# A change to a kernel

A Trainium2 kernel in raw Bass. Each change is traced through the code before it is run; then its result is given, and at the end why.

## The inputs

From the reference program:

~~~python
kernel_name = 'mk_gnn_preln_d4_gnn_r16_704b61'
~~~

The reference program's inputs, by name, type and shape:

~~~text
x: float32 [512, 512]
src: int32 [16384]
dst: int32 [16384]
edge_type_2: int32 [16384]
edge_weight: float32 [16384]
node_vec1: float32 [512, 1]
L0_gnn_W_gcn: float32 [2, 512, 512]
L0_gnn_b_gcn: float32 [2, 512]
L0_gnn_W_mlp: float32 [2, 512, 512]
L0_gnn_b_mlp: float32 [2, 512]
L1_gnn_f_w1: float32 [64, 16]
L1_gnn_f_b1: float32 [16]
L1_gnn_f_w2: float32 [16, 16]
L1_gnn_f_b2: float32 [16]
L1_gnn_s1_w: float32 [4, 16, 512]
L1_gnn_s1_b: float32 [4, 512]
L1_gnn_b1_w: float32 [4, 16, 512]
L1_gnn_b1_b: float32 [4, 512]
L1_gnn_wq: float32 [4, 512, 512]
L1_gnn_bq: float32 [4, 512]
L1_gnn_wk: float32 [4, 512, 512]
L1_gnn_bk: float32 [4, 512]
L1_gnn_wv: float32 [4, 512, 512]
L1_gnn_bv: float32 [4, 512]
L1_gnn_wo: float32 [4, 512, 512]
L1_gnn_bo: float32 [4, 512]
L1_gnn_s2_w: float32 [4, 16, 512]
L1_gnn_s2_b: float32 [4, 512]
L1_gnn_b2_w: float32 [4, 16, 512]
L1_gnn_b2_b: float32 [4, 512]
L1_gnn_m_w1: float32 [4, 512, 512]
L1_gnn_m_b1: float32 [4, 512]
L1_gnn_m_w2: float32 [4, 512, 512]
L1_gnn_m_b2: float32 [4, 512]
L2_gnn_W: float32 [512, 512]
L2_gnn_b: float32 [512]
L2_gnn_diffusion_weights: float32 [4]
L3_gnn_basis1: float32 [30, 512, 512]
L3_gnn_att1: float32 [2, 30]
L3_gnn_gate_w1: float32 [2, 512, 1]
L3_gnn_root1: float32 [512, 512]
L3_gnn_bias1: float32 [512]
L3_gnn_basis2: float32 [30, 512, 512]
L3_gnn_att2: float32 [2, 30]
L3_gnn_gate_w2: float32 [2, 512, 1]
L3_gnn_root2: float32 [512, 512]
L3_gnn_bias2: float32 [512]
~~~

## The kernel

This version passes the check below. Parts that the changes do not touch are left out, as marked.

~~~python
from contextlib import ExitStack
import concourse.bass as bass
from concourse import mybir
ALU = mybir.AluOpType
ACT = mybir.ActivationFunctionType
AX = mybir.AxisListType
F32 = mybir.dt.float32
F32R = mybir.dt.float32r
I32 = mybir.dt.int32
I16 = mybir.dt.int16
U8 = mybir.dt.uint8
P = 128
NODES = 512
D = 512
NT = NODES // P
# ... lines 16 to 23 stand in the diff
FREQS = 32
# ... lines 25 to 30 stand in the diff
SCALE = DH ** -0.5
# ... lines 32 to 34 left out
class Tiles:
    def __init__(self, names, base, banks=RING):
        self.at = {n: j for j, n in enumerate(names)}
        self.base, self.n, self.banks = base, len(names), banks
        self.end = base + len(names)
    def bank(self, name):
        return self.at[name] % self.banks
def l1_order():
# ... lines 43 to 52 left out
    o += [("o", 0)] + ln("b", 0) + [("o", 1)] + ln("b", 1) + [("Tb", 0), ("o", 2)] + ln("b", 2)
# ... lines 54 to 67 stand in the diff
        order1 = l1_order()
        n1 = Tiles(order1, cnt.end)
        assert n1.n % RING == 0
        PER = n1.n
        n2 = Tiles([("T", t) for t in range(4)] + [("A", k, t) for k in range(STEPS + 1) for t in range(4)],
# ... lines 73 to 83 left out
        hi2, e = highs([n for n in n2.at if n[0] == "T" or n[1] < STEPS], HI1 + BLOCKS * PERH)
# ... lines 85 to 91 stand in the diff
        sel = sb("sel", [P, 7, P], F32R)
        stk = sb("stk", [P, NODES], F32R)
# ... lines 94 to 112 left out
        gwh = sb("gwh", [P, 2, KT, 2], F32R)
# ... lines 114 to 119 stand in the diff
        cg = ExitStack()
        craw = sb("craw", [P, 2, D], ctx=cg)
        cond = sb("cond", [P, 4, D], F32R, ctx=cg)
        braw = sb("braw", [P, D], ctx=cg)
        brow = sb("brow", [P, D], F32R, ctx=cg)
# ... lines 125 to 130 stand in the diff
        efl = sb("efl", [P, 3, P], ctx=ec2)
        srcT = sb("srcT", [P, ET], ctx=ec2)
# ... lines 133 to 146 stand in the diff
        rnd = sb("rnd", [2 * FREQS, NODES], ctx=ec2)
# ... lines 148 to 156 left out
        An_l = sb("An_l", [P, NT, NODES], F32R, ctx=ec)
# ... lines 158 to 164 stand in the diff
        diag = sb("diag", [P, NT, P], ctx=ec)
# ... lines 166 to 177 left out
        oT_h = sb("oT_h", [P, HEADS, NODES], F32R, ctx=c1)
# ... lines 179 to 185 stand in the diff
        cg.close()
# ... lines 187 to 195 left out
        c3 = ExitStack()
        Z_h = sb("Z_h", [P, 2, NT, D], F32R, ctx=c3)
        Z_l = sb("Z_l", [P, 2, NT, D], F32R, ctx=c3)
        C_h = sb("C_h", [P, 2, NT, NODES], F32R, ctx=c3)
        C_l = sb("C_l", [P, 2, NT, NODES], F32R, ctx=c3)
# ... lines 201 to 203 left out
        y3 = sb("y3", [P, NT, D], ctx=c3y)
# ... lines 205 to 213 stand in the diff
        small_loaded = sem("small_loaded")
        x_loaded = sem("x_loaded")
        edges_loaded = sem("edges_loaded")
        tile_ready = sem("tile_ready")
        tile_taken = sem("tile_taken")
# ... lines 219 to 232 stand in the diff
        deg_step = sem("deg_step")
# ... lines 234 to 237 left out
        weight_loaded = [sem(f"weight_loaded{s}") for s in range(2)]
        weight_hi = sem("weight_hi")
        weight_lo = sem("weight_lo")
# ... lines 241 to 254 left out
        braw_loaded = sem("braw_loaded")
        brow_hi = sem("brow_hi")
        brow_ready = sem("brow_ready")
# ... lines 258 to 262 left out
        c_hi = sem("c_hi")
        c_ready = sem("c_ready")
# ... lines 265 to 268 left out
        def rows(ap):
            return ap.rearrange("(t p) n -> p t n", p=P)
        W1 = 4
        W2 = W1 + 6 * BLOCKS
        W3 = W2 + 1
        slot = lambda w: (w + 2) % 3
        def last_use(w):
            if w < W1:
                return n0.base + n0.at[(("U", "H")[w % 2], w // 2, 3)]
            if w < W2:
                i, j = divmod(w - W1, 6)
                return n1.base + i * PER + n1.at[(("v", "q", "k", "o", "M", "X")[j], 3)]
            if w == W2:
# ... lines 282 to 299 stand in the diff
                sp.dma_start(dst, src, allow_slow_non_contiguous=True).then_inc(small_loaded, 16)
# ... lines 301 to 317 left out
            def load_cond(b, n, ready):
                if ready is not None:
                    sp.wait_ge(cond_ready, ready)
                for k in range(2):
                    w_, b_ = l1[("s", "b")[k] + f"{n + 1}_w"], l1[("s", "b")[k] + f"{n + 1}_b"]
                    for g in range(3):
                        sp.dma_start(craw[32 * g:32 * g + COND, k, :],
                                     w_[bass.ds(b, 1)].rearrange("a c d -> (a c) d")).then_inc(cond_loaded, 16)
                    sp.dma_start(craw[96:98, k, :], b_[bass.ds(b, 1)].broadcast_to([2, D])).then_inc(cond_loaded, 16)
# ... lines 327 to 382 stand in the diff
            sp.wait_ge(out_stored, 16 * NT)
        @block.gpsimd
        def _(pool):
            g = nc.gpsimd
            for clear in (bias_raw, fw2, cb, craw, braw, ones, half, zero_l, minus_low, minus_loww, ident, quarter):
                v = clear[:].bitcast(F32) if clear is zero_l else clear[:]
                last = g.memset(v, 1.0 if clear is ones else -0.5 if clear is half else 0.0)
# ... lines 390 to 404 left out
            g.affine_select(out=ident[:], in_=ident[:], compare_op=ALU.not_equal, fill=1.0, base=0,
                            pattern=[[-1, P]], channel_multiplier=1)
# ... lines 407 to 412 stand in the diff
            g.iota(freq[FREQS:2 * FREQS, :], [[0, 1]], base=1, channel_multiplier=1, allow_small_or_imprecise_dtypes=True
# ... lines 414 to 445 left out
            for w in range(W3 + 3, W3 + 6):
                low_weight(w, slot(w), w % 2)
# ... lines 448 to 460 stand in the diff
                act.wait_ge(tile_ready, base + (T.at[name] + 1))
                src = bank(T, name)
# ... lines 463 to 468 stand in the diff
            a.activation(whiT[:], ring[:, pre.bank("tab"), 3 * P:4 * P], ACT.Copy).then_inc(whi_ready, 1)
            act.wait_ge(tile_taken, pre.base + pre.at["z1"] + 1)
# ... lines 471 to 480 stand in the diff
            for m in range(NT):
                act.wait_ge(deg_step, 7 + m)
                a.activation(An_h[:, m, :], Araw[:, m, :], ACT.Copy).then_inc(deg_act, 1)
            for l in range(2):
# ... lines 485 to 491 left out
                for t in range(NT):
# ... lines 493 to 496 left out
                    if l == 0:
                        act.wait_ge(leaky_ready, t + 1)
                        a.activation(hb_h[1][:, t, :], hv[:, t % 2, :], ACT.Copy).then_inc(hi_ready, 1)
# ... lines 500 to 511 stand in the diff
                    for j in range(NT):
                        act.wait_ge(tile_taken, after(("s", h, j)))
# ... lines 514 to 538 left out
                hwi(6, after(("o", NT - 1)))
# ... lines 540 to 545 stand in the diff
            for t in range(NT):
                high(n2, n2.base, ("A", 0, t), cur_h[:, 0, t, :])
            hw(W3 + 2)
            for k in range(1, STEPS):
# ... lines 550 to 557 stand in the diff
                act.wait_ge(tile_ready, n3.base + n3.at[("g", l)] + 1)
                a.activation(ge[:], ring[:, n3.bank(("g", l)), 0:2 * NT], ACT.Exp, scale=-1.0).then_inc(gate_exp, 1)
                act.wait_ge(gate_step, l + 1)
                for r in range(2):
                    for t in range(NT):
                        high(n3, n3.base, ("Z", l, r, t), Z_h[:, r, t, :], ACT.Identity,
                             scale=gate[:, 2 * t + r:2 * t + r + 1])
# ... lines 565 to 571 left out
        def _(dve):
            v = nc.vector
            def f(ap):
                return ap.bitcast(F32)
            def bank(T, name):
                return ring[:, T.bank(name), :]
            def ready(T, base, name):
                dve.wait_ge(tile_ready, base + (T.at[name] + 1))
            def taken(T, base, name):
                dve.wait_ge(tile_taken, base + (T.at[name] + 1))
# ... lines 582 to 610 left out
            dve.wait_ge(sel_step, 3)
# ... lines 612 to 617 stand in the diff
            dve.wait_ge(sel_step, 6)
            v.scalar_tensor_tensor(bias_rows[:], f(bias_rows[:]), minus_odd[:], bias_raw[:], ALU.mult, ALU.add).then_inc(sel_step, 1)
# ... lines 620 to 626 left out
            v.tensor_tensor(noise[:], noise[:], rnd[:], ALU.subtract).then_inc(emb_step, 1)
            dve.wait_ge(whi_ready, 1)
# ... lines 629 to 637 stand in the diff
            v.tensor_scalar(sil[0][:], sil[0][:], 1.0, None, ALU.add).then_inc(emb_step, 1)
# ... lines 639 to 643 left out
            v.tensor_scalar(xn_c := macc[:, 0, 0:NODES], bank(pre, "z2"), cb[:], None, ALU.add).then_inc(tile_taken, 1)
# ... lines 645 to 648 left out
            def split_cond(n, count):
# ... lines 650 to 652 left out
                v.scalar_tensor_tensor(cond[:, 2 * n:2 * n + 2, :], f(cond[:, 2 * n:2 * n + 2, :]), minus_loww[:], craw[:],
                                       ALU.mult, ALU.add).then_inc(cond_ready, 1)
# ... lines 655 to 710 stand in the diff
            for t in range(NT):
# ... lines 712 to 730 left out
            for m in range(NT):
                dve.wait_ge(deg_act, m + 1)
                v.tensor_tensor(An_l[:, m, :], Araw[:, m, :], f(An_h[:, m, :]), ALU.subtract).then_inc(deg_step, 1)
            for l in range(2):
# ... lines 735 to 742 stand in the diff
                    dve.wait_ge(leaky_ready, 4 * l + t + 1)
                    if l == 0:
                        dve.wait_ge(hi_ready, hi0[("H", 0, t)] + 1)
# ... lines 746 to 751 stand in the diff
                ins.then_inc(cnt_step, 1)
                return step[0]
            for j in range(NT):
# ... lines 755 to 773 left out
                counted(v.reciprocal(rinv[:, j:j + 1], rowsum[:, 0, j:j + 1]))
# ... lines 775 to 780 stand in the diff
            for t in range(NT):
                norm_stats(x[:, t, :], t, NT + t)
            for t in range(NT):
                normalise(xl[:, t, :], x[:, t, :], t, NT + t)
# ... lines 785 to 790 stand in the diff
# ... lines 791 to 794 left out
                        dve.wait_ge(tile_taken, b + (n1.at[("X", t)] + 1 - PER))
# ... lines 796 to 819 left out
                def probs(h, j):
# ... lines 821 to 824 left out
                    v.tensor_scalar(yp[:, j, :], yp[:, j, :], rden[:, j:j + 1], hasedge[:, j:j + 1], ALU.mult,
                                    ALU.mult).then_inc(probs_ready, 1)
                def attend(h):
# ... lines 828 to 833 stand in the diff
# ... lines 834 to 841 left out
                v.scalar_tensor_tensor(brow[:], f(brow[:]), minus_odd[:], braw[:], ALU.mult, ALU.add).then_inc(brow_ready, 1)
                value(0)
# ... lines 844 to 866 stand in the diff
# ... lines 867 to 871 left out
# ... lines 872 to 878 stand in the diff
            for t in range(NT):
                v.tensor_tensor(x[:, t, :], x[:, t, :], xl[:, t, :], ALU.add).then_inc(l2_step, 1)
# ... lines 881 to 896 left out
            for k in range(1, STEPS + 1):
                for t in range(NT):
# ... lines 899 to 904 left out
                    ins = v.scalar_tensor_tensor(acc2[:, t, :], bank(n2, name), rdw[:, k - 1, t:t + 1], acc2[:, t, :], ALU.mult, ALU.add)
# ... lines 906 to 922 left out
            for t in range(NT):
                c = slice(t * P, (t + 1) * P)
# ... lines 925 to 931 stand in the diff
                taken(n3, n3.base, ("g", l))
# ... lines 933 to 947 left out
        def _(pe):
            te = nc.tensor
# ... lines 950 to 956 left out
            def taken(T, base, name):
                pe.wait_ge(tile_taken, base + (T.at[name] + 1))
            def multiply(out, pairs):
                for n, (l, r) in enumerate(pairs):
                    last = te.matmul(out, l, r, start=n == 0, stop=n == len(pairs) - 1)
# ... lines 962 to 964 left out
            def cols(ap, k, m):
# ... lines 966 to 970 left out
            def transposes(out, ins):
                for n, ap in enumerate(ins):
                    last = te.transpose(out[:, n * P:(n + 1) * P], ap, ident[:])
# ... lines 974 to 976 left out
# ... lines 977 to 1007 stand in the diff
            pe.wait_ge(pass_dve, NT)
            out = begin(mid, mid.base, "deg")
            for j in range(NT):
                last = multiply(out[:, 2 * j:2 * j + 2], [(cols(Araw, m, j), ones[:, 0:2]) for m in range(NT)])
# ... lines 1012 to 1014 left out
            for j in range(NT):
                last = te.matmul(out[:, j * P:(j + 1) * P], ones[:], diag[:, j, :], start=True, stop=True)
# ... lines 1017 to 1147 left out
            for l in range(2):
# ... lines 1149 to 1166 left out
                for m in range(NT):
# ... lines 1168 to 1172 left out
                    else:
                        pairs = [bias_to_rows(6, bias_rows)]
                        pairs += [p for k in range(KT) for p in three(cols(h, k, m), cols(hl, k, m), wrh[:, k, :], wrl[:, k, :])]
                        pairs += [p for r in range(2) for t in range(NT) for p in
                                  three(C_h[:, r, t, m * P:(m + 1) * P], C_l[:, r, t, m * P:(m + 1) * P], Z_h[:, r, t, :], Z_l[:, r, t, :])]
# ... lines 1178 to 1183 stand in the diff
_L2 = ["W", "b", "diffusion_weights"]
# ... lines 1185 to 1187 left out
def kernel(**inputs):
# ... lines 1189 to 1194 left out
    for name in _INS:
        a = _np.ascontiguousarray(inputs[name])
        arrays[f"in_{name}"] = a
# ... lines 1198 to 1207 stand in the diff
~~~

## The check

Each version is built for the chip and then run in the instruction-level simulator with its race detector on. The run must end, and the outputs must be finite and agree with the reference within bounds. A version can fail by a data race, a semaphore race, a deadlock, NaN or inf, wrong values, a read of memory that it has not written, or a refusal by the build. The simulator fills memory that was never written with NaN and refuses most reads of bytes that still belong to an earlier tile.

## Change 1, to the kernel above

~~~diff
--- before.py
+++ after.py
@@ -16,8 +16,9 @@
 KT = D // P
 EDGES = 16384
 ET = EDGES // P
-GRP = 2
-NG = ET // GRP
+BODY = 8
+TURNS = ET // BODY
+SLOTS = 4
 HEADS = 4
 DH = D // HEADS
 BLOCKS = 4
@@ -25,6 +26,7 @@
 PERIOD = 16
 COND = 16
 BASES = 30
+BSLOTS = 3
 STEPS = 3
 RING = 7
 EPS = 1e-5
@@ -54,14 +56,14 @@
     o += [("Tb", 1), ("o", 3)] + ln("b", 3) + [("Tb", 2), ("Tb", 3)]
     o += [("M", m) for m in range(KT)] + [("X", t) for t in range(NT)]
     return o
-def program(nc, x_d, src_d, dst_d, type_d, w_d, noise_d, l0, l1, l2, l3, out_d, mix_d):
+def program(nc, x_d, src_d, dst_d, type_d, w_d, noise_d, l0, l1, l2, l3, out_d, mix_d, ct_d):
     top = ExitStack()
     with top:
         def sb(name, shape, dt=F32, ctx=top):
             return ctx.enter_context(nc.sbuf_tensor(name, shape, dt))
         def sem(name):
             return top.enter_context(nc.semaphore(name))
-        pre = Tiles(["tab", "z1", "z2"], 0)
+        pre = Tiles(["tab", "flag", "z1", "z2"], 0)
         mid = Tiles(["deg", "dinv"], pre.end)
         n0 = Tiles([(s, l, t) for l in range(2) for s in ("G", "U", "H") for t in range(4)], mid.end)
         cnt = Tiles([("C", j) for j in range(NT)], n0.end)
@@ -85,7 +87,6 @@
         hi3, e = highs([n for n in n3.at if n[0] in ("T", "Z") or (n[0] == "R" and n[1] == 0)], e)
         x = sb("x", [P, NT, D])
         mask = sb("mask", [P, NT, NODES])
-        CT = [sb(f"CT{r}", [P, NT, NODES], I16) for r in range(2)]
         adj = sb("adj", [P, NT, NODES], U8)
         ident = sb("ident", [P, P])
         ones = sb("ones", [P, P])
@@ -114,6 +115,9 @@
         gwl = sb("gwl", [P, 2, KT, 2], F32R)
         ge = sb("ge", [P, 2 * NT])
         gate = sb("gate", [P, 2 * NT])
+        att = sb("att", [P, 2, 2, BASES])
+        bas = sb("bas", [P, BSLOTS, D])
+        macc = sb("macc", [P, 2, D])
         wraw = [sb(f"wraw{s}", [P, KT, D]) for s in range(2)]
         wh = [sb(f"wh{s}", [P, KT, D], F32R) for s in range(3)]
         wl = [sb(f"wl{s}", [P, KT, D], F32R) for s in range(3)]
@@ -125,6 +129,7 @@
         ec = ExitStack()
         Araw = sb("Araw", [P, NT, NODES], ctx=ec)
         Csum = sb("Csum", [P, NT, NODES], ctx=ec)
+        CT = [sb(f"CT{r}", [P, NT, NODES], I16, ctx=ec) for r in range(2)]
         ec2 = ExitStack()
         eint = sb("eint", [P, 3, P], I32, ctx=ec2)
         ewt = sb("ewt", [P, P], ctx=ec2)
@@ -133,14 +138,19 @@
         dstT = sb("dstT", [P, ET], ctx=ec2)
         whiT = sb("whiT", [P, ET], F32R, ctx=ec2)
         wloT = sb("wloT", [P, ET], ctx=ec2)
-        isr = [sb(f"isr{r}", [P, ET], ctx=ec2) for r in range(2)]
+        isr1 = sb("isr1", [P, ET], ctx=ec2)
         iota = sb("iota", [P, NODES], ctx=ec2)
         zero_l = sb("zero_l", [P, P], F32R, ctx=ec2)
-        ohs = sb("ohs", [P, 2, GRP, NODES], F32R, ctx=ec2)
-        ohd = sb("ohd", [P, 2, GRP, 4, P], F32R, ctx=ec2)
-        basis = [sb(f"basis{s}", [P, KT, D], ctx=ec2) for s in range(2)]
-        macc = sb("macc", [P, 2, KT * D], ctx=ec2)
-        att = sb("att", [P, 2, 2, BASES], ctx=ec2)
+        ohs = sb("ohs", [P, SLOTS, NODES], F32R, ctx=ec2)
+        ohd = sb("ohd", [P, SLOTS, 4, P], F32R, ctx=ec2)
+        eblk = sb("eblk", [P, P], I32, ctx=ec2)
+        hit = sb("hit", [P, NT, P], ctx=ec2)
+        tile_hit = sb("tile_hit", [P, NT], ctx=ec2)
+        turn_of = sb("turn_of", [P, 3, TURNS], ctx=ec2)
+        turn_hit = sb("turn_hit", [P, NT, TURNS], ctx=ec2)
+        pow2 = sb("pow2", [P, NT, TURNS], ctx=ec2)
+        bits_f = sb("bits_f", [P, NT], ctx=ec2)
+        turn_bits = sb("turn_bits", [P, NT], I32, ctx=ec2)
         bias_raw = sb("bias_raw", [P, D], ctx=ec2)
         selv = sb("selv", [P, 2, 7, P], ctx=ec2)
         noise = sb("noise", [2 * FREQS, NODES], ctx=ec2)
@@ -158,7 +168,7 @@
         hb_h = [sb(f"hb_h{i}", [P, NT, D], F32R, ctx=ec) for i in range(2)]
         hb_l = [sb(f"hb_l{i}", [P, NT, D], F32R, ctx=ec) for i in range(2)]
         D2 = sb("D2", [P, NODES], ctx=ec)
-        xn0 = sb("xn0", [P, NT, D], ctx=ec)
+        xn0 = mask
         slope = sb("slope", [P, 2, D], ctx=ec)
         hv = sb("hv", [P, 2, D], ctx=ec)
         dg = sb("dg", [P, 4, NT], ctx=ec)
@@ -179,7 +189,7 @@
         oT_l = sb("oT_l", [P, HEADS, NODES], F32R, ctx=c1)
         c1.close()
         cc = ExitStack()
-        Cskip = sb("Cskip", [P, 2 * NT, NODES], ctx=cc)
+        Cskip = sb("Cskip", [P, 3 * NT, NODES], ctx=cc)
         ctmp = [sb(f"ctmp{i}", [P, NODES], ctx=cc) for i in range(4)]
         rowsum = sb("rowsum", [P, 2, NT], ctx=cc)
         cc.close()
@@ -205,9 +215,10 @@
         c3y.close()
         hT_h.append(sb("hT_h1", [P, KT, NODES], F32R, ctx=c3))
         hT_l.append(sb("hT_l1", [P, KT, NODES], F32R, ctx=c3))
+        Cr = [sb(f"Cr{r}", [P, NT, NODES], I16, ctx=c3) for r in range(2)]
         c3.close()
         ring = top.enter_context(nc.psum_tensor("ring", [P, RING, 512], F32))
-        edge_ps = [ring[:, 4, :], ring[:, 5, :], ring[:, 6, :]]
+        edge_ps = [[ring[:, 4 - 3 * (m % 2) + j, :] for j in range(3)] for m in range(NT)]
         const_ready = sem("const_ready")
         const_step = sem("const_step")
         sel_step = sem("sel_step")
@@ -219,14 +230,19 @@
         hi_ready = sem("hi_ready")
         table_ready = sem("table_ready")
         whi_ready = sem("whi_ready")
+        flags_ready = sem("flags_ready")
+        dst_ready = sem("dst_ready")
         onehot_ready = sem("onehot_ready")
+        scaled_ready = sem("scaled_ready")
         onehot_used = sem("onehot_used")
         pass_ready = sem("pass_ready")
         pass_act = sem("pass_act")
         pass_dve = sem("pass_dve")
-        basis_loaded = [sem(f"basis_loaded{s}") for s in range(2)]
+        ct_stored = sem("ct_stored")
+        ct_loaded = sem("ct_loaded")
+        basis_loaded = [sem(f"basis_loaded{s}") for s in range(BSLOTS)]
         basis_used = sem("basis_used")
-        mixed = sem("mixed")
+        mix_clear = sem("mix_clear")
         mix_stored = sem("mix_stored")
         emb_step = sem("emb_step")
         emb_act = sem("emb_act")
@@ -282,18 +298,25 @@
                 return n2.base + n2.at[("A", 0, 3)]
             l, j = divmod(w - W3, 3)
             return n3.base + n3.at[("Z", l, j, 3) if j < 2 else ("R", l, 3)]
+        def block_weight(i, j):
+            return l1[("wv", "wq", "wk", "wo", "m_w1", "m_w2")[j]][bass.ds(i, 1)].rearrange("a (t p) n -> p (a t) n", p=P)
+        def weight_source(w):
+            if w < W1:
+                return rows(l0[("W_gcn", "W_mlp")[w % 2]][w // 2])
+            if w < W2:
+                return block_weight(*divmod(w - W1, 6))
+            if w == W2:
+                return rows(l2["W"])
+            l, j = divmod(w - W3, 3)
+            return mix_d[l, j].rearrange("p (k n) -> p k n", k=KT) if j < 2 else rows(l3["root"][l])
+        scales = [None, isr1[:], wloT[:], whiT[:].bitcast(F32)]
+        scaled_by_act = lambda u: 4 - u % 2
         @block.sync
         def _(sp):
             for t, d in enumerate((src_d, dst_d, type_d)):
                 sp.dma_start(eint[:, t, :], d.rearrange("(t p) -> t p", p=P)).then_inc(edges_loaded, 16)
             sp.dma_start(ewt[:], w_d.rearrange("(t p) -> t p", p=P)).then_inc(edges_loaded, 16)
             sp.dma_start(x[:], rows(x_d)).then_inc(x_loaded, 16)
-            def load_weight(w, src, even):
-                if not (isinstance(w, int) and w < 2):
-                    sp.wait_ge(weight_lo, w - 1)
-                sp.dma_start(wraw[even][:], rows(src)).then_inc(weight_loaded[even], 16)
-            load_weight(0, l0["W_gcn"][0], 0)
-            load_weight(1, l0["W_mlp"][0], 1)
             sp.wait_ge(const_ready, 1)
             n_small = [0]
             def small(dst, src):
@@ -327,56 +350,55 @@
             sp.wait_ge(cond_clear, 1)
             load_cond(0, 0, None)
             load_cond(0, 1, 1)
-            for l in range(2):
-                src = l3["basis"][l]
-                with sp.Fori(0, BASES // 2) as q:
-                    for s in range(2):
-                        sp.wait_ge(basis_used, q * 2 + (BASES * l + s + 1))
-                        sp.dma_start(basis[s][:], src[bass.ds(q * 2 + s, 1)].rearrange("a (t p) n -> p (a t) n", p=P)
-                                     ).then_inc(basis_loaded[s], 16)
-                sp.wait_ge(mixed, 2 * l + 2)
-                for r in range(2):
-                    sp.dma_start(mix_d[l, r], macc[:, r, :]).then_inc(mix_stored, 16)
-            load_weight(2, l0["W_gcn"][1], 0)
-            load_weight(3, l0["W_mlp"][1], 1)
-            load_weight(W1, l1["wv"][0], 0)
-            load_weight(W1 + 1, l1["wq"][0], 1)
-            def block_loads(i, nxt, nxt_v, nxt_q):
-                sp.wait_ge(brow_ready, i)
+            def bases(c, g):
+                l, k = (c // KT, c % KT) if isinstance(c, int) else (1, c - KT)
+                for s in range(BSLOTS):
+                    sp.wait_ge(basis_used, c * BASES + (g * BSLOTS + (s + 1)))
+                    src = l3["basis"][l][bass.ds(g * BSLOTS + s, 1), bass.ds(k * P, P), :]
+                    sp.dma_start(bas[:, s, :], src.rearrange("a k n -> (a k) n")).then_inc(basis_loaded[s], 16)
+            def store_mix(c):
+                l, k = (c // KT, c % KT) if isinstance(c, int) else (1, c - KT)
+                sp.wait_ge(basis_used, c * BASES + (BASES + BSLOTS))
+                sp.dma_start(mix_d[l].rearrange("r p n -> p r n")[:, :, bass.ds(k * D, D)], macc[:]).then_inc(mix_stored, 16)
+            GROUPS = BASES // BSLOTS
+            bases(0, 0)
+            for c in range(KT):
+                with sp.Fori(1, GROUPS) as g:
+                    bases(c, g)
+                bases(c + 1, 0)
+                store_mix(c)
+                if c == 1:
+                    sp.wait_ge(pass_act, 2 * NT)
+                    sp.wait_ge(pass_dve, NT)
+                    for r in range(2):
+                        sp.dma_start(ct_d[r], CT[r][:]).then_inc(ct_stored, 16)
+            def load_biases(i):
                 for j, name in enumerate(("bv", "bq", "bk", "bo", "m_b1", "m_b2")):
                     sp.dma_start(braw[2 * j:2 * j + 2, :], l1[name][bass.ds(i, 1)].broadcast_to([2, D])
                                  ).then_inc(braw_loaded, 16)
-                w = lambda name: l1[name][bass.ds(i, 1)].rearrange("a k n -> (a k) n")
-                load_weight(i * 6 + (W1 + 2), w("wk"), 0)
-                load_weight(i * 6 + (W1 + 3), w("wo"), 1)
-                load_weight(i * 6 + (W1 + 4), w("m_w1"), 0)
-                load_weight(i * 6 + (W1 + 5), w("m_w2"), 1)
+            def block_loads(i, nxt, last):
+                c = i + KT
                 load_cond(nxt, 0, i * 2 + 2)
-                load_weight(i * 6 + (W1 + 6), nxt_v, 0)
+                with sp.Fori(1, EARLY // 2) as g:
+                    bases(c, g)
+                if not last:
+                    sp.wait_ge(brow_ready, i + 1)
+                    load_biases(nxt)
+                with sp.Fori(EARLY // 2, EARLY) as g:
+                    bases(c, g)
                 load_cond(nxt, 1, i * 2 + 3)
-                load_weight(i * 6 + (W1 + 7), nxt_q, 1)
+                with sp.Fori(EARLY, GROUPS) as g:
+                    bases(c, g)
+                if not last:
+                    bases(c + 1, 0)
+                store_mix(c)
+            load_biases(0)
             with sp.Fori(0, BLOCKS - 1) as i:
-                nx = lambda name: l1[name][bass.ds(i + 1, 1)].rearrange("a k n -> (a k) n")
-                block_loads(i, i + 1, nx("wv"), nx("wq"))
-            sp.wait_ge(mix_stored, 64)
-            mixw = lambda l, r: mix_d[l, r].rearrange("p (k n) -> p k n", k=KT)
-            wsrc = []
-            for l in range(2):
-                wsrc += [mixw(l, 0), mixw(l, 1), rows(l3["root"][l])]
-            def load_last(w, src):
-                sp.wait_ge(weight_lo, w - 1)
-                sp.dma_start(wraw[w % 2][:], src).then_inc(weight_loaded[w % 2], 16)
-            i = BLOCKS - 1
-            sp.wait_ge(brow_ready, i)
-            for j, name in enumerate(("bv", "bq", "bk", "bo", "m_b1", "m_b2")):
-                sp.dma_start(braw[2 * j:2 * j + 2, :], l1[name][i:i + 1].broadcast_to([2, D])).then_inc(braw_loaded, 16)
-            for j, name in enumerate(("wk", "wo", "m_w1", "m_w2")):
-                load_last(i * 6 + W1 + 2 + j, rows(l1[name][i]))
-            load_cond(i, 0, i * 2 + 2)
-            load_last(W2, rows(l2["W"]))
-            load_cond(i, 1, i * 2 + 3)
-            for j in range(6):
-                load_last(W3 + j, wsrc[j])
+                block_loads(i, i + 1, False)
+            block_loads(BLOCKS - 1, BLOCKS - 1, True)
+            sp.wait_ge(tile_taken, n2.base)
+            for r in range(2):
+                sp.dma_start(Cr[r][:], ct_d[r]).then_inc(ct_loaded, 16)
             for t in range(NT):
                 sp.wait_ge(tile_taken, n3.base + n3.at[("R", 1, t)] + 1)
                 sp.dma_start(out_d[t * P:(t + 1) * P, :], x[:, t, :]).then_inc(out_stored, 16)
@@ -407,6 +429,9 @@
             g.iota(iota[:], [[1, NODES]], base=0, channel_multiplier=0, allow_small_or_imprecise_dtypes=True)
             g.iota(selv[:, 0, :, :], [[-2, 7], [0, P]], base=0, channel_multiplier=1, allow_small_or_imprecise_dtypes=True)
             g.iota(rowno[:], [[0, 1]], base=0, channel_multiplier=1)
+            g.iota(turn_of[:, 0, :], [[-BODY, TURNS]], base=0, channel_multiplier=1, allow_small_or_imprecise_dtypes=True)
+            for q in range(TURNS):
+                g.memset(pow2[:, :, q], float(2 ** q))
             g.iota(freq[0:FREQS, :], [[0, 1]], base=1, channel_multiplier=1, allow_small_or_imprecise_dtypes=True
                    ).then_inc(const_step, 1)
             pool.wait_ge(const_step, 5)
@@ -448,13 +473,20 @@
         @block.scalar
         def _(act):
             a = nc.scalar
-            def high_weight(w, s, r, half_w, freed):
+            def high_weight(w, s, r, half_w, freed, following):
+                if following is not None:
+                    if not (isinstance(w, int) and w == 0):
+                        act.wait_ge(weight_lo, w)
+                    act.dma_start(wraw[1 - r][:], following).then_inc(weight_loaded[1 - r], 16)
                 act.wait_ge(weight_loaded[r], half_w * 16 + 16)
                 if freed is not None:
                     act.wait_ge(tile_ready, freed)
                 a.activation(wh[s][:], wraw[r][:], ACT.Copy).then_inc(weight_hi, 1)
             def hw(w):
-                high_weight(w, slot(w), w % 2, w // 2, last_use(w - 3) + 1 if w >= 3 else None)
+                if w + 1 == W3 or w + 1 == W3 + 3:
+                    act.wait_ge(mix_stored, 16 * KT * (1 if w + 1 == W3 else 2))
+                high_weight(w, slot(w), w % 2, w // 2, last_use(w - 3) + 1 if w >= 3 else None,
+                            weight_source(w + 1) if w + 1 < W3 + 6 else None)
             def bank(T, name):
                 return ring[:, T.bank(name), :]
             def high(T, base, name, out, func=ACT.Copy, **kw):
@@ -463,6 +495,7 @@
                 if len(out.shape) == 3:
                     src = src.rearrange("p (a b) -> p a b", a=out.shape[1])
                 a.activation(out, src, func, **kw).then_inc(hi_ready, 1)
+            act.dma_start(wraw[0][:], weight_source(0)).then_inc(weight_loaded[0], 16)
             act.wait_ge(emb_step, 4)
             a.activation(rnd[:], noise[:], ACT.Sin, scale=TURN).then_inc(emb_act, 1)
             act.wait_ge(tile_ready, pre.base + pre.at["tab"] + 1)
@@ -471,10 +504,24 @@
             a.activation(sil[0][:], sil[1][:], ACT.Exp, scale=-1.0).then_inc(emb_act, 1)
             hw(0)
             hw(1)
+            act.wait_ge(flags_ready, 1)
             for m in range(NT):
+                bits = act.value_load(turn_bits[0:1, m:m + 1], min_val=0, max_val=2 ** TURNS - 1)
+                with act.Fori(0, TURNS) as q:
+                    with act.If(((bits >> q) & 1) > 0):
+                        for u in range(BODY):
+                            n = q * BODY + (m * ET + u)
+                            act.wait_ge(dst_ready, n + 1)
+                            s, e = u % SLOTS, bass.ds(q * BODY + u, 1)
+                            for r in range(1, scaled_by_act(u)):
+                                last = a.activation(ohd[:, s, r, :], ohd[:, s, 0, :].bitcast(F32), ACT.Copy,
+                                                    scale=scales[r][:, e])
+                            last.then_inc(scaled_ready, 1)
+                    with act.Else():
+                        act.drain().then_inc(scaled_ready, BODY)
                 act.wait_ge(pass_ready, m + 1)
-                a.activation(CT[0][:, m, :], edge_ps[1], ACT.Copy).then_inc(pass_act, 1)
-                a.activation(Araw[:, m, :], edge_ps[0], ACT.Copy).then_inc(pass_act, 1)
+                a.activation(CT[1][:, m, :], edge_ps[m][2], ACT.Copy).then_inc(pass_act, 1)
+                a.activation(Araw[:, m, :], edge_ps[m][0], ACT.Copy).then_inc(pass_act, 1)
             for t in range(NT):
                 act.wait_ge(ln_xn, t + 1)
                 a.activation(hb_h[0][:, t, :], xn0[:, t, :], ACT.Relu).then_inc(h0_hi, 1)
@@ -500,12 +547,16 @@
             for j in range(NT):
                 act.wait_ge(cnt_step, CNT * j + 2)
                 a.activation(ctmp[3][:], ctmp[1][:], ACT.Ln).then_inc(cnt_act, 1)
-            with act.Fori(0, BLOCKS) as i:
+            def block_highs(i, last):
                 b = i * PER + n1.base
                 def hi(name, out, func=ACT.Copy):
                     high(n1, b, name, out, func)
                 def hwi(j, freed):
-                    high_weight(None, j % 3, j % 2, i * 3 + (W1 // 2 + j // 2), freed)
+                    if last:
+                        hw(W1 + 6 * i + j)
+                    else:
+                        high_weight(i * 6 + (W1 + j), j % 3, j % 2, i * 3 + (W1 // 2 + j // 2), freed,
+                                    block_weight(i + (j + 1) // 6, (j + 1) % 6))
                 def after(name):
                     return b + (n1.at[name] + 1)
                 def exps(h):
@@ -540,6 +591,9 @@
                 for m in range(KT):
                     hi(("M", m), vm_h[:, m, :], ACT.Relu)
                 hwi(7, after(("M", KT - 1)))
+            with act.Fori(0, BLOCKS - 1) as i:
+                block_highs(i, False)
+            block_highs(BLOCKS - 1, True)
             hw(W3 + 1)
             for t in range(NT):
                 high(n2, n2.base, ("T", t), y2T_h[:, :, t * P:(t + 1) * P])
@@ -550,8 +604,9 @@
                 for t in range(NT):
                     high(n2, n2.base, ("A", k, t), cur_h[:, k % 2, t, :], ACT.Identity, scale=rinv[:, t:t + 1])
             act.wait_ge(y_ready, 2 * NT)
+            act.wait_ge(ct_loaded, 32)
             for r in range(2):
-                a.activation(C_h[:, r, :, :], CT[r][:], ACT.Copy).then_inc(c_hi, 1)
+                a.activation(C_h[:, r, :, :], Cr[r][:], ACT.Copy).then_inc(c_hi, 1)
             for t in range(NT):
                 high(n3, n3.base, ("T", t), hT_h[0][:, :, t * P:(t + 1) * P])
             for l in range(2):
@@ -612,6 +667,19 @@
             v.tensor_scalar(minus_odd[:], rowno[:], -1.0, None, ALU.mult).then_inc(sel_step, 1)
             dve.wait_ge(edges_loaded, 64)
             v.tensor_copy(efl[:], eint[:]).then_inc(table_ready, 1)
+            v.tensor_scalar(eblk[:], eint[:, 1, :], P.bit_length() - 1, None, ALU.arith_shift_right).then_inc(table_ready, 1)
+            v.tensor_scalar(turn_of[:, 1, :], turn_of[:, 0, :], 0.0, None, ALU.is_ge).then_inc(table_ready, 1)
+            dve.wait_ge(table_ready, 3)
+            for m in range(NT):
+                last = v.tensor_scalar(hit[:, m, :], eblk[:], float(m), None, ALU.is_equal)
+            last.then_inc(table_ready, 1)
+            v.scalar_tensor_tensor(turn_of[:, 2, :], turn_of[:, 0, :], BODY - 1.0, turn_of[:, 1, :], ALU.is_le, ALU.mult
+                                   ).then_inc(table_ready, 1)
+            dve.wait_ge(table_ready, 5)
+            v.reduce_max(tile_hit[:], hit[:], AX.X).then_inc(table_ready, 1)
+            dve.wait_ge(table_ready, 6)
+            v.tensor_tensor(turn_hit[:], tile_hit[:].unsqueeze(2).broadcast_to([P, NT, TURNS]),
+                            turn_of[:, 2, :].unsqueeze(1).broadcast_to([P, NT, TURNS]), ALU.mult).then_inc(table_ready, 1)
             dve.wait_ge(small_loaded, 16 * SMALL)
             v.tensor_copy(bias_rows[:], bias_raw[:]).then_inc(sel_step, 1)
             v.tensor_copy(gwh[:], gw[:]).then_inc(sel_step, 1)
@@ -629,9 +697,15 @@
             tab = bank(pre, "tab")
             v.tensor_copy(srcT[:], tab[:, 0:P])
             v.tensor_copy(dstT[:], tab[:, P:2 * P])
-            v.tensor_scalar(isr[0][:], tab[:, 2 * P:3 * P], 0.0, None, ALU.is_equal)
-            v.tensor_scalar(isr[1][:], tab[:, 2 * P:3 * P], 0.0, None, ALU.not_equal).then_inc(table_ready, 1)
+            v.tensor_scalar(isr1[:], tab[:, 2 * P:3 * P], 0.0, None, ALU.not_equal).then_inc(table_ready, 1)
             v.tensor_tensor(wloT[:], tab[:, 3 * P:4 * P], f(whiT[:]), ALU.subtract).then_inc(tile_taken, 1)
+            ready(pre, pre.base, "flag")
+            v.scalar_tensor_tensor(turn_hit[:].rearrange("p m q -> p (m q)"), bank(pre, "flag")[:, 0:NT * TURNS], 1.0,
+                                   pow2[:].rearrange("p m q -> p (m q)"), ALU.min, ALU.mult).then_inc(tile_taken, 1)
+            taken(pre, pre.base, "flag")
+            v.reduce_sum(bits_f[:], turn_hit[:], AX.X).then_inc(table_ready, 1)
+            dve.wait_ge(table_ready, 9)
+            v.tensor_copy(turn_bits[:], bits_f[:]).then_inc(flags_ready, 1)
             ready(pre, pre.base, "z1")
             v.tensor_scalar(sil[1][:], bank(pre, "z1")[0:COND, :], fb1[:], None, ALU.add).then_inc(tile_taken, 1)
             dve.wait_ge(emb_act, 2)
@@ -655,56 +729,62 @@
             split_cond(0, 0)
             split_cond(1, 1)
             dve.wait_ge(emb_step, 9)
-            v.memset(macc[:], 0.0).then_inc(mixed, 1)
-            v.engine_nop().then_inc(basis_used, 2)
-            dve.wait_ge(mixed, 1)
-            dve.wait_ge(table_ready, 2)
+            v.engine_nop().then_inc(basis_used, BSLOTS)
+            def clear_mix(c):
+                if not (isinstance(c, int) and c == 0):
+                    dve.wait_ge(mix_stored, c * 16)
+                v.memset(macc[:], 0.0).then_inc(mix_clear, 1)
+            def mix_at(c, g, s):
+                n = c * BASES + g * BSLOTS + s
+                l = c // KT if isinstance(c, int) else 1
+                dve.wait_ge(basis_loaded[s], c * (16 * BASES // BSLOTS) + (g * 16 + 16))
+                if isinstance(g, int) and g == 0 and s == 0:
+                    dve.wait_ge(mix_clear, c + 1)
+                dve.wait_ge(basis_used, n + BSLOTS)
+                e = bass.ds(g * BSLOTS + s, 1)
+                for r in range(2):
+                    last = v.scalar_tensor_tensor(macc[:, r, :], bas[:, s, :], att[:, l, r, e], macc[:, r, :], ALU.mult, ALU.add)
+                last.then_inc(basis_used, 1)
+            def turn(m, q, bits):
+                with dve.If(((bits >> q) & 1) > 0):
+                    for u in range(BODY):
+                        n = q * BODY + (m * ET + u)
+                        s, e = u % SLOTS, bass.ds(q * BODY + u, 1)
+                        dve.wait_ge(onehot_used, n + 1)
+                        cols = iota[:, m * P:(m + 1) * P]
+                        v.tensor_scalar(ohd[:, s, 0, :], cols, dstT[:, e], None, ALU.is_equal).then_inc(dst_ready, 1)
+                        for r in range(scaled_by_act(u), 4):
+                            v.tensor_scalar(ohd[:, s, r, :], cols, dstT[:, e], scales[r][:, e], ALU.is_equal, ALU.mult)
+                        v.tensor_scalar(ohs[:, s, :], iota[:], srcT[:, e], None, ALU.is_equal).then_inc(onehot_ready, 1)
+                with dve.Else():
+                    dve.drain().then_inc(dst_ready, BODY)
+                    dve.drain().then_inc(onehot_ready, BODY)
+            dve.wait_ge(flags_ready, 1)
+            dve.wait_ge(table_ready, 9)
             dve.wait_ge(tile_taken, pre.base + 1)
-            BODY = 8
-            TURNS = ET // GRP // BODY
-            def onehots(m, q, u):
-                n = q * BODY + u
-                dve.wait_ge(onehot_used, n + (m * (ET // GRP) + 1))
-                for k in range(GRP):
-                    e = bass.ds(n * GRP + k, 1)
-                    s = u % 2
-                    v.tensor_scalar(ohs[:, s, k, :], iota[:], srcT[:, e], None, ALU.is_equal)
-                    cols = iota[:, m * P:(m + 1) * P]
-                    for r, val in enumerate((f(whiT[:, e]), wloT[:, e], isr[0][:, e], isr[1][:, e])):
-                        last = v.tensor_scalar(ohd[:, s, k, r, :], cols, dstT[:, e], val, ALU.is_equal, ALU.mult)
-                last.then_inc(onehot_ready, 1)
-            def mix(l, first, q, s, r):
-                b = q * 2 + (first + s)
-                if r == 0:
-                    dve.wait_ge(basis_loaded[s], q * 16 + (BASES * l + first) // 2 * 16 + 16)
-                dve.wait_ge(basis_used, b + (BASES * l + 2))
-                ins = v.scalar_tensor_tensor(macc[:, r, :], basis[s][:].rearrange("p a b -> p (a b)"), att[:, l, r, bass.ds(b, 1)],
-                                             macc[:, r, :], ALU.mult, ALU.add)
-                if r == 1:
-                    ins.then_inc(basis_used, 1)
-            def turn(m, q, with_mix):
-                for u in range(BODY):
-                    onehots(m, q, u)
-                    if with_mix and u % 2:
-                        mix(m // 2, (m % 2) * 2 * TURNS, q, u // 4, (u // 2) % 2)
+            MT = BASES // 2
             for m in range(NT):
-                bases = min(BASES - (m % 2) * 2 * TURNS, 2 * TURNS)
-                with dve.Fori(0, bases // 2) as q:
-                    turn(m, q, True)
-                for q in range(bases // 2, TURNS):
-                    turn(m, q, False)
+                if m % 2 == 0:
+                    clear_mix(m // 2)
+                    dve.wait_ge(mix_clear, m // 2 + 1)
+                bits = dve.value_load(turn_bits[0:1, m:m + 1], min_val=0, max_val=2 ** TURNS - 1)
+                with dve.Fori(0, MT // BSLOTS) as g:
+                    for s in range(BSLOTS):
+                        mix_at(m // 2, g + (m % 2) * (MT // BSLOTS), s)
+                        turn(m, g * BSLOTS + s, bits)
+                for q in range(MT, TURNS):
+                    turn(m, q, bits)
                 dve.wait_ge(pass_ready, m + 1)
-                v.tensor_copy(CT[1][:, m, :], edge_ps[2])
+                v.tensor_copy(Csum[:, m, :], edge_ps[m][1])
                 dve.wait_ge(pass_act, 2 * m + 1)
-                v.tensor_tensor(Csum[:, m, :], edge_ps[2], CT[0][:, m, :], ALU.add).then_inc(pass_dve, 1)
-                if m % 2:
-                    l = m // 2
-                    dve.wait_ge(basis_used, BASES * (l + 1) + 2)
-                    v.engine_nop().then_inc(mixed, 1)
-                    dve.wait_ge(mix_stored, 32 * (l + 1))
-                    if l == 0:
-                        v.memset(macc[:], 0.0).then_inc(mixed, 1)
-                        dve.wait_ge(mixed, 3)
+                v.tensor_tensor(CT[0][:, m, :], edge_ps[m][1], CT[1][:, m, :], ALU.subtract).then_inc(pass_dve, 1)
+            mixes = [(c, g, s) for c in (2, 3) for g in range(BASES // BSLOTS) for s in range(BSLOTS)]
+            def mix_some(count):
+                for c, g, s in mixes[:count]:
+                    if g == s == 0:
+                        clear_mix(c)
+                    mix_at(c, g, s)
+                del mixes[:count]
             dve.wait_ge(x_loaded, 16)
             for t in range(NT):
                 norm_stats(x[:, t, :], t, t)
@@ -735,8 +815,10 @@
                 gb, ub = 1 - l, l
                 for m in range(KT):
                     low(n0, n0.base, ("G", l, m), hi0[("G", l, m)], hb_l[gb][:, m, :], hb_h[gb][:, m, :])
+                    mix_some(2)
                 for m in range(KT):
                     low(n0, n0.base, ("U", l, m), hi0[("U", l, m)], hb_l[ub][:, m, :], hb_h[ub][:, m, :])
+                    mix_some(2)
                 for t in range(NT):
                     dve.wait_ge(slope_ready, 4 * l + t + 1)
                     v.tensor_tensor(hv[:, t % 2, :], bank(n0, ("H", l, t)), slope[:, t % 2, :], ALU.max).then_inc(leaky_ready, 1)
@@ -746,6 +828,7 @@
                         v.tensor_tensor(hb_l[1][:, t, :], hv[:, t % 2, :], f(hb_h[1][:, t, :]), ALU.subtract).then_inc(tile_taken, 1)
                     else:
                         v.tensor_tensor(x[:, t, :], x[:, t, :], hv[:, t % 2, :], ALU.add).then_inc(tile_taken, 1)
+                    mix_some(2)
             step = [0]
             def counted(ins):
                 step[0] += 1
@@ -775,6 +858,8 @@
                 dve.wait_ge(cnt_act, j + 1)
                 counted(v.scalar_tensor_tensor(mask[:, j, :], ctmp[3][:], 1.0 / SCALE, ctmp[0][:], ALU.mult, ALU.add))
                 assert step[0] == CNT * (j + 1)
+                mix_some(3)
+            assert not mixes
             dve.wait_ge(cnt_step, CNT * NT)
             for k in range(STEPS):
                 v.tensor_scalar(rdw[:, k, :], rinv[:], dw[:, k + 1:k + 2], None, ALU.mult).then_inc(l2_step, 1)
@@ -785,6 +870,7 @@
                 dve.wait_ge(ln_xn, NT + t + 1)
                 v.tensor_scalar(xl[:, t, :], xl[:, t, :], 0.0, None, ALU.max).then_inc(xl_ready, 1)
             dve.wait_ge(xl_ready, NT)
+            dve.wait_ge(ct_stored, 32)
             with dve.Fori(0, BLOCKS) as i:
                 b = i * PER + n1.base
                 hb = i * PERH + HI1
@@ -828,6 +914,12 @@
                     for m in range(NT):
                         lo(("PT", h, m), PT_l[:, m, :], PT_h[:, m, :])
                     lo(("PV", h), oT_l[:, h, :], oT_h[:, h, :])
+                order = [(g, s) for g in range(BASES // BSLOTS) for s in range(BSLOTS)]
+                def mix_some(count):
+                    for g, s in order[:count]:
+                        mix_at(i + KT, g, s)
+                    del order[:count]
+                clear_mix(i + KT)
                 stats_of("a", 0)
                 stats_of("a", 1)
                 conditioned("a", 0)
@@ -844,23 +936,31 @@
                 transposed("a", 1)
                 conditioned("a", 3)
                 value(1)
+                mix_some(1)
                 transposed("a", 2)
                 value(2)
+                mix_some(1)
                 transposed("a", 3)
                 value(3)
+                mix_some(2)
                 for h in range(HEADS):
                     lo(("q", h), qk_l[:, 0, :], qk_h[:, 0, :])
+                    mix_some(1)
                     if h:
                         probs(h - 1, NT - 1)
                     lo(("k", h), qk_l[:, 1, :], qk_h[:, 1, :])
+                    mix_some(2)
                     if h:
                         attend(h - 1)
+                        mix_some(2)
                     masked(h, 0)
                     for j in range(1, NT):
                         masked(h, j)
                         probs(h, j - 1)
                 probs(HEADS - 1, NT - 1)
                 attend(HEADS - 1)
+                mix_some(2)
+                assert len(order) == (BASES // BSLOTS - EARLY) * BSLOTS
                 for t in range(NT):
                     residual("o", t)
                     taken(n1, b, ("o", t))
@@ -872,7 +972,9 @@
                 split_cond(0, i * 2 + 2)
                 for m in range(KT):
                     lo(("M", m), vm_l[:, m, :], vm_h[:, m, :], func=ALU.max, scalar=0.0)
+                    mix_some(1)
                 split_cond(1, i * 2 + 3)
+                mix_some(2)
                 for t in range(NT):
                     residual("X", t)
             dve.wait_ge(tile_taken, n2.base)
@@ -925,7 +1027,7 @@
                 low(n3, n3.base, ("T", t), hi3[("T", t)], hT_l[0][:, :, c], hT_h[0][:, :, c])
             for r in range(2):
                 dve.wait_ge(c_hi, r + 1)
-                v.tensor_tensor(C_l[:, r, :, :], CT[r][:], f(C_h[:, r, :, :]), ALU.subtract).then_inc(c_ready, 1)
+                v.tensor_tensor(C_l[:, r, :, :], Cr[r][:], f(C_h[:, r, :, :]), ALU.subtract).then_inc(c_ready, 1)
             for l in range(2):
                 dve.wait_ge(gate_exp, l + 1)
                 v.tensor_scalar(gate[:], ge[:], 1.0, None, ALU.add).then_inc(tile_taken, 1)
@@ -977,31 +1079,42 @@
             pe.wait_ge(table_ready, 1)
             out = ring[:, pre.bank("tab"), :]
             transposes(out, [efl[:, 0, :], efl[:, 1, :], efl[:, 2, :], ewt[:]]).then_inc(tile_ready, 1)
+            pe.wait_ge(table_ready, 7)
+            te.matmul(ring[:, pre.bank("flag"), 0:NT * TURNS], ones[:], turn_hit[:].rearrange("p m q -> p (m q)"),
+                      start=True, stop=True).then_inc(tile_ready, 1)
             pe.wait_ge(small_loaded, 16 * SMALL)
             pe.wait_ge(emb_act, 1)
             te.matmul(ring[0:COND, pre.bank("z1"), :], fw1[:], rnd[:], start=True, stop=True).then_inc(tile_ready, 1)
             pe.wait_ge(emb_step, 7)
             te.matmul(ring[:, pre.bank("z2"), :], fw2[:], sil[0][:], start=True, stop=True).then_inc(tile_ready, 1)
             zeros = zero_l[:].unsqueeze(1).broadcast_to([P, NODES // P, P])
-            BODY = 8
-            TURNS = ET // GRP // BODY
+            pe.wait_ge(flags_ready, 1)
             for m in range(NT):
-                if m:
-                    pe.wait_ge(pass_act, 2 * m)
-                    pe.wait_ge(pass_dve, m)
-                for n, ps in enumerate(edge_ps):
+                if m == 1:
+                    pe.wait_ge(tile_taken, pre.end)
+                if m >= 2:
+                    pe.wait_ge(pass_act, 2 * m - 2)
+                    pe.wait_ge(pass_dve, m - 1)
+                bits = pe.value_load(turn_bits[0:1, m:m + 1], min_val=0, max_val=2 ** TURNS - 1)
+                ps_w, ps_c, ps_c1 = edge_ps[m]
+                for ps in edge_ps[m]:
                     last = te.matmul(ps, zero_l[:], zeros, start=True, stop=False)
                 if m == 0:
-                    last.then_inc(onehot_used, 2)
+                    last.then_inc(onehot_used, SLOTS)
                 with pe.Fori(0, TURNS) as q:
-                    for u in range(BODY):
-                        pe.wait_ge(onehot_ready, q * BODY + (m * (ET // GRP) + u + 1))
-                        for k in range(GRP):
-                            s = u % 2
-                            for r, ps in enumerate((edge_ps[0], edge_ps[0], edge_ps[1], edge_ps[2])):
-                                last = te.matmul(ps, ohd[:, s, k, r, :], ohs[:, s, k, :], start=False, stop=False)
-                        last.then_inc(onehot_used, 1)
-                for ps in edge_ps:
+                    with pe.If(((bits >> q) & 1) > 0):
+                        for u in range(BODY):
+                            n = q * BODY + (m * ET + u)
+                            s = u % SLOTS
+                            pe.wait_ge(onehot_ready, n + 1)
+                            te.matmul(ps_c, ohd[:, s, 0, :], ohs[:, s, :], start=False, stop=False)
+                            pe.wait_ge(scaled_ready, n + 1)
+                            for r, ps in ((1, ps_c1), (2, ps_w), (3, ps_w)):
+                                last = te.matmul(ps, ohd[:, s, r, :], ohs[:, s, :], start=False, stop=False)
+                            last.then_inc(onehot_used, 1)
+                    with pe.Else():
+                        pe.drain().then_inc(onehot_used, BODY)
+                for ps in edge_ps[m]:
                     last = te.matmul(ps, zero_l[:], zeros, start=False, stop=True)
                 last.then_inc(pass_ready, 1)
             pe.wait_ge(pass_act, 2 * NT)
@@ -1178,6 +1291,7 @@
                     multiply(begin(n3, B, ("R", l, m)), pairs).then_inc(tile_ready, 1)
 SMALL = 8 + 7 + 1 + 2 + 6 + 1
 CNT = 10
+EARLY = 8
 _L0 = ["W_gcn", "b_gcn", "W_mlp", "b_mlp"]
 _L1 = ["f_w1", "f_b1", "f_w2", "f_b2", "s1_w", "s1_b", "b1_w", "b1_b", "wq", "bq", "wk", "bk", "wv", "bv", "wo", "bo",
        "s2_w", "s2_b", "b2_w", "b2_b", "m_w1", "m_b1", "m_w2", "m_b2"]
@@ -1198,10 +1312,11 @@
         d[name] = nc.dram_tensor(f"in_{name}", a.shape, _mybir.dt.from_np(a.dtype), kind="ExternalInput").ap()
     out = nc.dram_tensor("out", (NODES, D), _mybir.dt.float32, kind="ExternalOutput").ap()
     mix_d = nc.dram_tensor("mix_scratch", (2, 2, P, KT * D), _mybir.dt.float32).ap()
+    ct_d = nc.dram_tensor("count_scratch", (2, P, NT, NODES), _mybir.dt.int16).ap()
     l0 = {n: d[f"L0_gnn_{n}"] for n in _L0}
     l1 = {n: d[f"L1_gnn_{n}"] for n in _L1}
     l2 = {"W": d["L2_gnn_W"], "b": d["L2_gnn_b"], "dw": d["L2_gnn_diffusion_weights"]}
     l3 = {n: [d[f"L3_gnn_{n}{l}"] for l in (1, 2)] for n in ("basis", "att", "gate_w", "root", "bias")}
-    program(nc, d["x"], d["src"], d["dst"], d["edge_type_2"], d["edge_weight"], d["node_vec1"], l0, l1, l2, l3, out, mix_d)
+    program(nc, d["x"], d["src"], d["dst"], d["edge_type_2"], d["edge_weight"], d["node_vec1"], l0, l1, l2, l3, out, mix_d, ct_d)
     r = _run(nc, [arrays], core_ids=[0])
     return r.results[0]["out"]
~~~

### Trace

1. The hunks in order.
- Constants: BODY=8, TURNS=16, SLOTS=4, BSLOTS=3. `pre` gains tile "flag", giving tab 0, flag 1, z1 2, z2 3, so pre.end=4.
- Buffers: CT moves into `ec`; `att`, `bas`, `macc` move to the top stack; new hit/turn tensors; `xn0 = mask`; Cskip grows to 3*NT; `Cr` is added at the end of c3.
- PSUM: `edge_ps[m]` is banks 4,5,6 for even m and 1,2,3 for odd m.
- Semaphores: flags_ready, dst_ready, scaled_ready, ct_stored, ct_loaded, mix_clear, three basis_loaded.
- SP: weight loads leave; basis chunks, mix stores, the CT store and the Cr load arrive.
- GpSimd: turn_of and pow2. ACT: issues weight DMAs and scales one-hots. DVE: flags, conditional turns, spread mixing. PE: flag matmul and conditional edge matmuls. The kernel tail gains ct_d.

2. table_ready. The increments are efl 1, eblk 2, turn_of[1] 3, last hit 4, turn_of[2] 5, tile_hit 6, turn_hit 7, isr1 8, bits_f 9. The waits 3, 5, 6, 7 and 9 each name the value after their producer. `turn_hit` is rewritten only after `ready(pre, pre.base, "flag")`, so PE has read it. The flag output uses 64 columns of bank 1, and DVE reads it once from PSUM with the second input in SBUF, which is legal.

3. Are the flags right? Partition t holds edge tile t; eblk = dst >> 7; hit is 1 where the block is m. turn_of is t−8q, kept for 0..7. The ones-matmul sums over t, min with 1, times 2^q; the sum is at most 65535, exact in fp32. The shift has an int32 input, an int32 output and an integer immediate, in line with the bit-vector mode of the Trainium skill's page on DVE scalar operands.

4. tile_taken and PE order. PE produces tab, flag, z1, z2, and DVE takes them in that order, so values 1 to 4 match the names. m=1 writes banks 1,2,3, last read for flag, z1 and z2; `pe.wait_ge(tile_taken, pre.end)` waits for 4.

5. Edge slots. onehot_used starts at 4. Tile n=0 waits 1, n=3 waits 4, n=4 waits 5, which needs tile 0 used. Middle: m=1, q=2, u=5 gives n=149, slot 1, wait 150, so tile 145 is finished. Last: n=511 waits 512. A skipped turn adds 8 on every semaphore: DVE to dst_ready and onehot_ready, ACT to scaled_ready, PE to onehot_used. Could PE's skip count free a slot still being read? The increment sits on `pe.drain()`, and a drain waits for an idle engine. Each semaphore has one incrementing engine.

6. Split of scaling. For even u ACT writes r=1,2,3; for odd u ACT writes 1,2 and DVE writes 3 before `ohs`. ACT writes only after dst_ready n+1, itself behind onehot_used n+1. PE waits onehot_ready for r=0 and scaled_ready for the rest. isr1 and wloT are complete before the first dst_ready, by `dve.wait_ge(table_ready, 9)` and the tile_taken wait. r=1 goes to ps_c1 and r=2,3 to ps_w, as their scales need.

7. Evacuation. ACT reads edge_ps[m][2] and [0], DVE reads only [1], so no bank is shared between them. CT[0] = total − CT[1] waits pass_act 2m+1, reached by the CT[1] copy. m=2 returns to banks 4–6 behind pass_act 2 and pass_dve 1; m=3 returns to 1–3 behind 4 and 2.

8. Mixing, prologue. basis_used starts at 3. Base n waits n+3, the prior accumulate. The loader for group g, slot s waits 30c+3g+s+1: c=0,g=1,s=0 waits 4; c=1,g=0,s=2 waits 33, all 30 bases done. basis_loaded per slot climbs 160 per chunk, matching `16 * BASES // BSLOTS`. m=0 and 1 take 15 each for chunk 0, m=2 and 3 for chunk 1. Chunks 2 and 3 need 60: 24 per layer gives 48, plus 4·3=12, as `assert not mixes` demands. Clearing chunk 1 waits mix_stored 16.

9. Mixing in blocks: can SP and DVE block each other? SP has groups 0..7 issued before load_cond(nxt,1), which needs split_cond(0). DVE mixes before that split: 1+1+2=4, heads 4·3+3·2=18, then 2, total 24 = EARLY·3. The remaining 4+2=6 follow. SP's bias wait `brow_ready, i + 1` comes after groups 1..3, and brow is made before the block's first mix. At i=0 clear_mix waits 64 from chunks 0..3; at i=3, 112. No cycle results.

10. Weights on ACT. hw(0) issues weight 1; hw(1) waits weight_lo 1, then refills wraw[0], whose high and low readers are both finished if the low conversion follows the high one. In the loop j=7 prefetches block i+1, j=2. In the last block, hw(28) waits mix_stored 64 before mix_d[0]; hw(W3+2) waits 128, all eight chunks. GpSimd's order for low_weight is left out, so only its unchanged position is known.

11. CT's life. Araw 8 KiB, Csum 8 KiB and CT 8 KiB make 24 KiB; Cskip is 12·2048 = 24 KiB, so ctmp starts past CT if cc starts at ec's base. The store waits pass_act 8 and pass_dve 4. DVE waits ct_stored 32 before the blocks; the earlier `xl` write precedes that wait, and xl's allocation is left out. The ct_d reload waits tile_taken n2.base, whose last increments follow DVE's ct_stored wait, so the DRAM write-read is ordered.

12. Cr. It is written while the n2 phase runs. c3 puts it beyond Z and C (64 KiB) and beyond hT_h1 and hT_l1 (16 KiB). Whether an n2 buffer reaches that offset rests on left-out allocations. ACT waits ct_loaded 32, and DVE reads Cr behind c_hi.

13. `xn0 = mask`: mask's printed writes are in the count phase, after the n0 tiles are taken. `xn_c` needs 512 columns of macc, which still has them, and the clear follows emb_step 9. Total SBUF cannot be formed from the printed lines.

14. No printed count or order fails. The riskiest access is the early DMA into Cr, whose printed guard is `sp.wait_ge(tile_taken, n2.base)`; next is CT against the reused ec space, closed for the blocks by `dve.wait_ge(ct_stored, 32)`. The forecast is a pass, with residual doubt on a race through hidden overlays.

Verdict before the run: it passes the check (chance of passing: 77 in 100).

### Result

The version passed the check.

## Why change 1 passed

A near version failed with a semaphore race:

~~~text
SemaphoreRace: The program ends on core 0 but no engine of the core is ordered after these semaphore increments. Wait for each on core 0 before the program ends (a plain Pool drain also waits for Pool's own DMAs):
  semaphore $152 braw_loaded: SP (I-615) (incremented it to 400), SP (I-616) (incremented it to 416), SP (I-617) (incremented it to 432), 2 more, and last SP (I-620) (incremented it to 480)
~~~

From that version to this one:

~~~diff
--- before.py
+++ after.py
@@ -382,6 +382,7 @@
                 with sp.Fori(1, EARLY // 2) as g:
                     bases(c, g)
-                sp.wait_ge(brow_ready, i + 1)
-                load_biases(nxt)
+                if not last:
+                    sp.wait_ge(brow_ready, i + 1)
+                    load_biases(nxt)
                 with sp.Fori(EARLY // 2, EARLY) as g:
                     bases(c, g)
~~~

The easy place to break is the peeled last block. SP now loads the biases a block ahead: `load_biases(0)` before the loop, then `load_biases(nxt)` inside `block_loads`. Each call makes 6 DMAs of 16, or 96 on `braw_loaded`. With `if not last:` the calls are one before the loop and three in `sp.Fori(0, BLOCKS - 1)`, so 4 · 96 = 384, one set for each of the four blocks.

The near version called it in `block_loads(BLOCKS - 1, BLOCKS - 1, True)` as well. That fifth set takes the semaphore from 384 to 480. The message names exactly those six increments, 400, 416, 432, two more, and 480, all issued by SP, and says no engine is ordered after them. DVE has no fifth block that would need them. The DVE wait on `braw_loaded` is left out; that it ends at 384 is inferred from the six increments listed.

The deciding rule comes from the message: some engine of the core must be ordered after each DMA's increment before the program ends. The guard also skips `sp.wait_ge(brow_ready, i + 1)`, which served only that extra load. `if not last: bases(c + 1, 0)` keeps basis prefetches balanced in the same way: eight chunks are loaded and eight mixed. What the extra loads would do on a chip is not run.

The trace in hindsight. The forecast rests mainly on steps 5, 8 and 9, whose counts recompute: 24 bases mixed before `split_cond(0, i * 2 + 2)`, 6 after, and chunk waits of 64 and 112. Step 9 looked at the bias wait only for a cycle; no step counted the `braw_loaded` increments in the peeled block (384 in all), where the near version broke, so that risk was left unclosed. The pass settles for the checker the doubts of steps 12 to 14 about `Cr`, `xn0 = mask` and total space. Steps 10 to 13 rested partly on left-out lines: the order of GpSimd's low weights, the base of `xl` and `ec`, and the n2 buffers.

To carry over. When loads are moved one iteration ahead and the last iteration is peeled, count each DMA semaphore's total against the blocks that consume it; a surplus prefetch that nothing waits for can leave increments that no engine is ordered after at the program's end.
